# A change to a kernel

A Trainium2 kernel in raw Bass. Each change is traced through the code before it is run; then its result is given, and at the end why.

## The inputs

From the reference program:

~~~python
kernel_name = 'mk_metaformer_d2_conv_nchw128_r4_c515b0'
~~~

The reference program's inputs, by name, type and shape:

~~~text
x: float32 [4, 32, 28, 28]
L0_conv_w_shift1: float32 [32, 32, 1, 1]
L0_conv_w_add1: float32 [32, 32, 1, 1]
L0_conv_bn1_gamma: float32 [32]
L0_conv_bn1_beta: float32 [32]
L0_conv_bn1_mean: float32 [32]
L0_conv_bn1_var: float32 [32]
L0_conv_w_shift2: float32 [32, 32, 3, 3]
L0_conv_w_add2: float32 [32, 32, 3, 3]
L0_conv_bn2_gamma: float32 [32]
L0_conv_bn2_beta: float32 [32]
L0_conv_bn2_mean: float32 [32]
L0_conv_bn2_var: float32 [32]
L0_ffn_ffn_w1: float32 [33, 19, 32, 128]
L0_ffn_ffn_b1: float32 [33, 19, 128]
L0_ffn_ffn_w2: float32 [33, 19, 128, 32]
L0_ffn_ffn_b2: float32 [33, 19, 32]
L0_ffn_wq: float32 [33, 19, 32, 32]
L0_ffn_wk: float32 [33, 19, 32, 32]
L0_ffn_wv: float32 [33, 19, 32, 32]
L0_ffn_wo: float32 [33, 19, 32, 32]
L0_ffn_attn_mask: bool [33, 19]
L0_ffn_ffn_mask: bool [33, 19]
L1_conv_w1: float32 [32, 32, 3, 3]
L1_conv_b1: float32 [32]
L1_conv_w2: float32 [32, 32, 3, 3]
L1_conv_b2: float32 [32]
L1_conv_s_in: float32 [1]
L1_conv_s_a1: float32 [1]
L1_conv_s_a2: float32 [1]
L1_ffn_sigma: float32 [16]
L1_ffn_phi: float32 [1024, 16]
L1_ffn_M_u: float32 [4, 3, 32, 32]
L1_ffn_M_phi_plus: float32 [4, 16, 32, 32]
L1_ffn_M_phi_minus: float32 [4, 16, 32, 32]
L1_ffn_log_weights: float32 [4]
L1_ffn_gumbel: float32 [4]
~~~

## The kernel

This version passes the check below. Parts that the changes do not touch are left out, as marked.

~~~python
from contextlib import ExitStack, contextmanager
import concourse.bass as bass
from concourse import mybir
F32 = mybir.dt.float32
BF16 = mybir.dt.bfloat16
I32 = mybir.dt.int32
U32 = mybir.dt.uint32
U8 = mybir.dt.uint8
ALU = mybir.AluOpType
ACT = mybir.ActivationFunctionType
AX = mybir.AxisListType
ds = bass.ds
P = 128
NIMG, C, SIDE = 4, 32, 28
T = SIDE * SIDE
QU = T // 4
HT = T // 2
HROWS = SIDE // 2
PS_ = SIDE + 2
PADF = 904
NB, NOPS, HID = 33, 19, 128
# ... lines 22 to 24 left out
QT, NQ = 112, 7
NK = 16
NPH = T // 2
LE, LO = NPH + 127, NPH + 128
MAGIC = 12582912.0
SCALE = float(C) ** -0.5
SEGS = [(0, 49, 3), (49, 98, 2), (98, 196, 1), (196, 392, 0)]
PC = dict(g=0, be=2, mu=4, va=6, cb=8, sc=10, lw=13, gu=17, sg=21, n=25)
_c, CC = 0, {}
for _n, _w in (("bones", 128), ("vsel", 32), ("spread", 512), ("eps5", 1), ("eps6", 1), ("head", 0), ("ident", 128), ("nident", 128), ("sel1", 256), ("sel2", 256), ("corr", 128),
               ("perm", 128), ("zero", 128), ("ones", 128), ("dsel", 128), ("dmask", 1),
               ("iota", 4), ("blk4", NB), ("opw", NOPS)):
# ... lines 37 to 72 stand in the diff
    with e.Fori(0, STEPS[0]):
        with e.If(e.snap(code, min_val=0, max_val=4 * NB + 7) > 0):
            with e.Fori(0, STEPS[1]):
                with e.If(e.snap(code, min_val=0, max_val=4 * NB + 7) > 0):
# ... lines 77 to 83 left out
def build(nc, x, par, con, ws1, wa1c, wa1r, ws2, wa2c, wa2r, amt, fmt, fwa, fwb, aw,
          cw1, cw2, phe, pho, mpp, mpm, mu, out):
    with ExitStack() as ctx:
        def sb(name, shape, dt=F32):
            return ctx.enter_context(nc.sbuf_tensor(name, shape, dt))
# ... lines 89 to 111 stand in the diff
        W1R = sb("W1R", [P, HID + 1]); W1B = sb("W1B", [P, 4, HID]); W2S = sb("W2S", [P, C + 1])
# ... lines 113 to 129 stand in the diff
            a = CC[name]
            return CON[0:rows, a:a + (w or P)]
        def par_(name, i=0, w=1):
            return PAR[:, PC[name] + i:PC[name] + i + w]
        def half(ap, h):
            return ap[:, h * HT:(h + 1) * HT]
        def quarter(ap, q):
            return ap[:, q * QU:(q + 1) * QU]
        def rows(ap, h, dh=0, dw=0):
            v = ap[:, 0:PS_ * PS_].rearrange("p (a b) -> p a b", a=PS_)
            return v[:, h * HROWS + dh:h * HROWS + dh + HROWS, dw:dw + SIDE]
        def bank(b, w=HT, rows_=slice(0, P)):
# ... lines 142 to 158 stand in the diff
            "wmx_part wmx_rows wmx_row wmx_bc q_sc q_chain cq_chain cq_done x2_ready q_xin cc_done cv_relu cv_q x3_ready "
            "wexp w_soft w_chain sg_ready d_chain d_ready ar_done ut_done ut_ready urv_ready u_done uev_act uev_dve mix_done y_ready stored"
        ).split()}
        ctx.enter_context(nc.allow_non_contiguous_dma("weights' rows are short"))
        block = ctx.enter_context(nc.Block())
# ... lines 164 to 176 stand in the diff
            sp.dma_start(MPM[:, :, :], mpm).then_inc(s["mst_in"], 16)
            for b in range(NIMG):
                sp.dma_start(MUR[32 * b:32 * b + 32, :, :], mu).then_inc(s["mst_in"], 16)
# ... lines 180 to 185 stand in the diff
            raw = sp.alloc_register("sp_raw")
            sp.load(raw, KINT[0:1, 0:1], bass_reorder=False)
            sp.reg_mov(code, sp.snap(raw) & (OPW - 1))
            chosen = sp.alloc_register("sp_chosen")
            sp.reg_mov(chosen, 1)
            with active_steps(sp, code) as c:
# ... lines 192 to 205 left out
                sp.sem_inc(s["sp_woke"], 1)
# ... lines 207 to 210 left out
            sp.dma_start(out, Y1[:, :]).then_inc(s["stored"], 16)
            sp.wait_ge(s["stored"], 16)
        @block.gpsimd
        def _(g):
            hd = CC["head"]
# ... lines 216 to 227 stand in the diff
                chain += 1
                ins.then_inc(s["d_chain"], 1)
                g.wait_ge(s["d_chain"], chain)
            g.wait_ge(s["mst_in"], 16 * 6)
# ... lines 232 to 251 left out
            g.wait_ge(s["cw_in"], 32)
            cq = 0
            def qlink(ins):
                nonlocal cq
                cq += 1
                ins.then_inc(s["cq_chain"], 1)
                g.wait_ge(s["cq_chain"], cq)
            for i, (src, dst) in enumerate(((CW1, CQ1), (CW2, CQ2))):
                qlink(g.tensor_scalar(src[:, :], src[:, :], QS[:, 2 + i:3 + i], -128.0, ALU.mult, ALU.max))
                qlink(g.tensor_scalar(src[:, :], src[:, :], 127.0, MAGIC, ALU.min, ALU.add))
                g.tensor_scalar(dst[:, :], src[:, :], -MAGIC, None, ALU.add).then_inc(s["cq_done"], 1)
# ... lines 263 to 280 stand in the diff
                for h in range(2):
                    a.wait_ge(s["ln_cent"], 2 * k + h + 1)
                    a.activation(half(SQ, h), half(XC, h), ACT.Square).then_inc(s["ln_sq"], 1)
# ... lines 284 to 330 stand in the diff
            norm(1, "eps5")
            a.wait_ge(s["decided"], 1)
# ... lines 333 to 395 left out
            for i in range(2):
                for h in range(2):
                    a.wait_ge(s["cc_done"], 2 * i + h + 1)
                    a.activation(half(SQ, h), bank(4 + h), ACT.Relu, bias=QS[:, 10 + i:11 + i],
                                 scale=QS[:, 8 + i:9 + i]).then_inc(s["cv_relu"], 1)
            norm(3, "eps5")
            a.wait_ge(s["zeroed"], 6)
            for h in range(2):
                a.wait_ge(s["ln_out"], 6 + h + 1)
                lo = h * HT
                a.activation(URV[:, 1024 - lo - HT:1024 - lo], UPZ[:, 2 + lo + HT - 1:2 + lo - 1:-1],
                             ACT.Copy).then_inc(s["urv_ready"], 1)
            a.wait_ge(s["ut_done"], 1)
            a.activation(UT[:, 0:4, :], PS[:, 4, 0:512].rearrange("p (i m) -> p i m", i=4), ACT.Copy).then_inc(s["ut_ready"], 1)
            for u in range(0, 64, 2):
                a.wait_ge(s["u_done"], u + 1)
                if u >= 8:
                    a.wait_ge(s["mix_done"], u // 4 - 1)
                a.activation(UEV[:, u % 8, :], bank(u % 6), ACT.Copy).then_inc(s["uev_act"], 1)
# ... lines 415 to 420 stand in the diff
                    v.tensor_tensor(half(XC, h), half(src, h), bank(h), ALU.subtract).then_inc(s["ln_cent"], 1)
                v.wait_ge(s["ln_sd"], k + 1)
                v.reciprocal(RSC[:, :], SDC[:, :]).then_inc(s["ln_rs"], 1)
                for h in range(2):
                    v.wait_ge(s["ln_bc"], 2 * k + h + 1)
                    v.tensor_tensor(dst(h), half(XC, h), bank(h), ALU.mult).then_inc(s["ln_out"], 1)
            nw = 0
            def wl(ins):
                nonlocal nw
                nw += 1
# ... lines 431 to 437 stand in the diff
            wl(v.tensor_scalar(WSM[:, 4:8], WSM[:, 0:4], WSM[:, 13:14], None, ALU.subtract))
            v.memset(WSM[:, 16:24], -1.0).then_inc(s["bn_chain"], 1)
            v.wait_ge(s["x_in"], 16)
# ... lines 441 to 478 stand in the diff
                nonlocal nk
                nk += 1
                ins.then_inc(s["key_chain"], 1)
# ... lines 482 to 509 left out
            v.wait_ge(s["cw_in"], 32)
            v.tensor_reduce(WMX[:, 0:1], CW1[:, :], AX.X, ALU.max, apply_absolute_value=True).then_inc(s["wmx_part"], 1)
            v.tensor_reduce(WMX[:, 1:2], CW2[:, :], AX.X, ALU.max, apply_absolute_value=True).then_inc(s["wmx_part"], 1)
            v.wait_ge(s["wexp"], 1)
            v.wait_ge(s["con_in"], 16)
            wl(v.reciprocal(WSM[:, 14:15], WSM[:, 12:13]))
            wl(v.tensor_scalar(WSM[:, 16:20], WSM[:, 8:12], WSM[:, 14:15], None, ALU.mult))
            wl(v.max(MX8[:, :], WSM[:, 16:24]))
            wl(v.max_index(WIX[:, :], MX8[:, :], WSM[:, 16:24]))
            wl(v.tensor_copy(WSM[:, 15:16], WIX[:, 0:1]))
# ... lines 520 to 572 stand in the diff
            norm(1, X1, lambda h: half(H, h))
            def decide(count):
                v.wait_ge(s["row_done"], count)
                row = PS[0:1, 6, 0:NOPS]
# ... lines 577 to 595 left out
            with active_steps(v, code) as c:
# ... lines 597 to 645 left out
                with v.If((c & 2) > 0):
# ... lines 647 to 652 left out
                    for u in range(1, 8, 2):
                        v.wait_ge(s["ffn_h1"], k * 8 + (u + 1))
                        v.tensor_scalar(HIDT[:, u, :], bank(u % 4), B1S, 0.0, ALU.add, ALU.max).then_inc(s["hid_dve"], 1)
                    v.wait_ge(s["ffn_out"], k * 2 + 2)
                    v.tensor_scalar(half(H, 1), bank(5), B2S, None, ALU.add).then_inc(s["ffn_h"], 1)
# ... lines 658 to 663 left out
                v.reg_mov(code, v.snap(code) & (OPW - 1))
            norm(2, X, lambda h: half(XN, h))
# ... lines 666 to 672 stand in the diff
                v.tensor_scalar(rows(XQP, h, 1, 1), grid(half(SD, h)), -MAGIC, None, ALU.add).then_inc(s["q_xin"], 1)
            for h in range(2):
                v.wait_ge(s["cv_relu"], h + 1)
                hold(half(SQ, h), QS[:, 5:6], 0.0, 255.0, half(XC, h))
                v.tensor_scalar(rows(HQP, h, 1, 1), grid(half(XC, h)), -MAGIC, None, ALU.add).then_inc(s["cv_q"], 1)
            for h in range(2):
# ... lines 679 to 681 left out
                v.scalar_tensor_tensor(half(X1, h), half(RS, h), par_("sc", 2), half(X, h), ALU.mult, ALU.add).then_inc(s["x3_ready"], 1)
# ... lines 683 to 698 left out
        def _(t):
            def mm(out_, lhsT, rhs, start=True, stop=True):
                return t.matmul(out_, lhsT, rhs, start=start, stop=stop, skip_group_check=True)
# ... lines 702 to 704 left out
            def spread(h, to):
                for q in (2 * h, 2 * h + 1):
                    last = mm(PS[:, to + h, QU * (q % 2):QU * (q % 2) + QU], con_("spread", 512)[:, P * q:P * q + P], RSC[:, :])
                return last
            def norm(k, src, ready=None):
# ... lines 710 to 716 left out
                for q in range(4):
                    t.wait_ge(s["ln_sq"], 2 * k + q // 2 + 1)
                    last = mm(PS[32 * q:32 * q + 32, 2, 0:QU], con_("vsel", C), quarter(SQ, q))
                last.then_inc(s["ln_var"], 1)
# ... lines 721 to 723 left out
                    spread(h, 0).then_inc(s["ln_bc"], 1)
            t.wait_ge(s["idle_src"], 1)
# ... lines 726 to 781 stand in the diff
                mm(PS[0:1, 6, 0:32], H[:, 0:1], con_("ident", 32)).then_inc(s["row_done"], 1)
                keep_warm(WARM["choice"])
# ... lines 784 to 791 left out
            with active_steps(t, code) as c:
                keep_warm(WARM["weights"])
                with t.If((c & 1) > 0):
# ... lines 795 to 800 left out
                    for j in range(NQ):
                        last = mm(PS[0:QT, 6 + j // 4, P * (j % 4):P * (j % 4) + P], H[:, QT * j:QT * j + QT], W4B[:, 2, :])
                    last.then_inc(s["v_proj"], 1)
                    t.wait_ge(s["keys_done"], k + 1)
                    def scores(b, j):
# ... lines 806 to 812 left out
                        for h in range(2):
                            last = mm(PS[0:QT, pr + h, 0:HT], KEYS[:, QT * j:QT * j + QT], half(QZ[:, b, :], h))
                        last.then_inc(s["st_done"], 1)
                    def maxima_transposed(b):
                        t.wait_ge(s["top_step"], k * 24 + (6 * b + 6))
                        for j in range(NQ):
                            last = mm(PS[0:QT, 2 + j // 4, QT * (j % 4):QT * (j % 4) + QT], TOP[0:QT, QT * j:QT * j + QT],
                                      con_("ident", QT, QT))
                        last.then_inc(s["top_tr"], 1)
                    def maxima_spread(b):
# ... lines 823 to 828 left out
                        for lo in (0, 112, 224, 336, 392, 448, 560, 672):
                            j, h = lo // QT, lo // HT
                            n = min(QT * (j + 1), HT if lo < HT else T) - lo
                            last = mm(PS[0:QT, 4 + h, lo - HT * h:lo - HT * h + n], SMX[0:QT, j:j + 1].to_broadcast([QT, QT]),
                                      con_("nident", QT, QT)[:, lo - QT * j:lo - QT * j + n])
                        last.then_inc(s["mrow_done"], 1)
                    def weigh(b, pair):
# ... lines 836 to 841 left out
                        for h in range(2):
                            for w in range(2):
                                for e in range(2):
                                    j = 2 * pair + e
                                    if j < NQ:
                                        q = 64 * w + 32 * e
                                        last = mm(PS[q:q + 32, 6 + h, 0:HT],
# ... lines 849 to 874 left out
                    for b in range(NIMG):
                        for q in range(4):
                            last = mm(PS[32 * q:32 * q + 32, 4, 0:QU], con_("dsel")[:, 32 * b:32 * b + 32], quarter(AE[b], q),
                                      b == 0, b == 3)
                    last.then_inc(s["att_den"], 1)
                    for h in range(2):
                        for b in range(NIMG):
                            last = mm(PS[32 * b:32 * b + 32, h, 0:HT], W4B[:, 3, 0:C], half(AE[b], h))
# ... lines 883 to 980 left out
    con = np.zeros((P, CC["n"]), np.float32)
# ... lines 982 to 985 left out
    for c8 in range(8):
# ... lines 987 to 990 left out
        cg, b, c8 = r // 32, (r // 8) % 4, r % 8
# ... lines 992 to 1019 left out
    par = np.zeros((P, PC["n"]), np.float32)
# ... lines 1021 to 1029 left out
    ws2 = i["L0_conv_w_shift2"].reshape(C, C, 9).transpose(1, 2, 0)
# ... lines 1031 to 1046 left out
        "wa1c": np.tile(i["L0_conv_w_add1"].reshape(C, C).T, (NIMG, 1)),
        "wa1r": i["L0_conv_w_add1"].reshape(C, C)[co_of_r],
        "ws2": ws2r,
        "wa2c": np.tile(wa2.transpose(1, 2, 0).reshape(C, 9 * C), (NIMG, 1)),
# ... lines 1051 to 1071 left out
~~~

## The check

Each version is built for the chip and then run in the instruction-level simulator with its race detector on. The run must end, and the outputs must be finite and agree with the reference within bounds. A version can fail by a data race, a semaphore race, a deadlock, NaN or inf, wrong values, a read of memory that it has not written, or a refusal by the build. The simulator fills memory that was never written with NaN and refuses most reads of bytes that still belong to an earlier tile.

## Change 1, to the kernel above

~~~diff
--- before.py
+++ after.py
@@ -37,36 +37,14 @@
     CC[_n] = _c
     _c += _w
 CC["n"] = _c
-def on_scalar(c8, cg):
-    return (c8 + 2 * cg) % 8 in (0, 3, 6) or (c8, cg) == (5, 0)
-RG = 3
-DVE_BY = [0]
-ACT_BY = [0]
-for _c8 in range(8):
-    _a = sum(on_scalar(_c8, _g) for _g in range(4))
-    ACT_BY.append(ACT_BY[-1] + _a)
-    DVE_BY.append(DVE_BY[-1] + 4 - _a)
-KINDS = ((0, 1, 1, 0, 0, 0, 2), (0, 1, 1, 2, 1, 0, 0), (1, 0, 1, 0, 0, 2, 1), (2, 0, 0, 1, 1, 1, 0))
-def _row_plan():
-    units = []
-    for cg in range(4):
-        on_act = [c8 for c8 in range(8) if on_scalar(c8, cg)]
-        on_dve = [c8 for c8 in range(8) if not on_scalar(c8, cg)]
-        acts = [(c8, (dw,)) for dw in range(3) for c8 in on_act]
-        pairs = [(c8, (0, 1)) for c8 in on_dve[:3]]
-        ones = [(c8, (2,)) for c8 in on_dve[:3]] + [(c8, (dw,)) for dw in range(3) for c8 in on_dve[3:]]
-        units.append([(acts, ones, pairs)[KINDS[cg][p % 7]].pop(0) for p in range(21)])
-    return [[units[cg][p] for cg in range(4)] for p in range(21)]
-PLAN = _row_plan()
-GROUPS = len(PLAN)
-assert GROUPS % RG == 0
-DVE_ROW = [0]
-ACT_ROW = [0]
-for _units in PLAN:
-    _a = sum(on_scalar(_u[0], _g) for _g, _u in enumerate(_units))
-    ACT_ROW.append(ACT_ROW[-1] + _a)
-    DVE_ROW.append(DVE_ROW[-1] + 4 - _a)
-PAIRS = sum(len(_u[1]) == 2 for _units in PLAN for _u in _units)
+def on_scalar(c8, cg=0):
+    return c8 in (1, 4, 6)
+RG = 5
+CQ = 8
+NG = CQ + 9 * CQ
+ON_ACT = [on_scalar(g % CQ) for g in range(NG)]
+ACT_UPTO = [sum(ON_ACT[:g]) for g in range(NG + 1)]
+DVE_UPTO = [g - a for g, a in enumerate(ACT_UPTO)]
 @contextmanager
 def active_steps(e, code):
     assert STEPS[0] * STEPS[1] * STEPS[2] >= NB
@@ -89,23 +67,30 @@
         def sem(name):
             return ctx.enter_context(nc.semaphore(name))
         PS = ctx.enter_context(nc.psum_tensor("PS", [P, 8, 512], F32))
-        X = sb("X", [P, T]); XN = sb("XN", [P, T]); XC = sb("XC", [P, T]); SQ = sb("SQ", [P, T])
-        SD = sb("SD", [P, T]); RS = sb("RS", [P, T]); SDC = sb("SDC", [P, QU]); RSC = sb("RSC", [P, QU]); Y1 = sb("Y1", [P, T])
-        H1P = sb("H1P", [P, PADF]); Y2P = sb("Y2P", [P, PADF])
+        X = sb("X", [P, T]); XN = sb("XN", [P, T])
+        TMP = sb("TMP", [P, NIMG * PS_ * PS_])
+        XC, SQ, SD, RS = (TMP[:, n * T:n * T + T] for n in range(4))
+        SDC = sb("SDC", [P, QU]); RSC = sb("RSC", [P, QU]); Y1 = sb("Y1", [P, T])
+        H1P = sb("H1P", [P, PADF]); S2P = sb("S2P", [P, PADF])
+        Y2R = TMP[:, :].rearrange("p (b t) -> p b t", b=NIMG)
         X1 = sb("X1", [P, T]); HSUM = sb("H", [P, PS_ * SIDE]); H = HSUM[:, 0:T]
-        arena = sb("arena", [P, 2 * NQ * T])
-        RING = arena[:, 0:4 * RG * T].rearrange("p (n t) -> p n t", n=4 * RG)
+        pool_ = sb("pool_", [P, 2 * NQ * T + NK * (NPH + 1)])
+        RING = pool_[:, 0:RG * NIMG * T].rearrange("p (n b t) -> p n b t", n=RG, b=NIMG)
+        arena = pool_[:, 0:2 * NQ * T]
+        HO = pool_[:, 2 * NQ * T:].rearrange("p (k t) -> p k t", k=NK)
         SCR = arena[:, :].rearrange("p (n t) -> p n t", n=2 * NQ)
         HIDT = arena[:, 0:4 * T].rearrange("p (n t) -> p n t", n=8)
         UEV = arena[:, 0:4 * T].rearrange("p (n t) -> p n t", n=8)
-        HE = sb("HE", [P, NK, NPH]); HO = sb("HO", [P, NK, NPH + 1])
+        HE = sb("HE", [P, NK, NPH])
         QZ = sb("QZ", [P, 4, T])
+        Y1R = QZ
         PAR = sb("PAR", [P, PC["n"]]); CON = sb("CON", [P, CC["n"]])
-        WS1 = sb("WS1", [P, P]); WA1 = sb("WA1", [P, C]); WA1R = sb("WA1R", [P, C])
-        WS2 = sb("WS2", [P, 9, P]); WA2 = sb("WA2", [P, 9 * C]); WA2R = sb("WA2R", [P, 9 * C])
+        WS1 = sb("WS1", [P, P]); DMK = sb("DMK", [P, 1]); CORRN = sb("CORRN", [P, C])
+        WA1 = sb("WA1", [P, CQ]); WA1R = sb("WA1R", [P, C])
+        WS2 = sb("WS2", [P, 9, P]); WA2 = sb("WA2", [P, 9 * CQ]); WA2R = sb("WA2R", [P, 9 * C])
         BN = sb("BN", [P, 24])
         AMT = sb("AMT", [P, NOPS * NB], U8); FMT = sb("FMT", [P, NOPS * NB], U8)
-        AMF = XC[:, 0:NOPS * NB]; KEYT = sb("KEYT", [P, NOPS * NB])
+        AMF = HSUM[:, 0:NOPS * NB]; KEYT = sb("KEYT", [P, NOPS * NB])
         LOOK = sb("LOOK", [P, NOPS * NB]); NEXT = sb("NEXT", [P, NOPS]); CAND = sb("CAND", [P, NOPS]); MX8 = sb("MX8", [P, 8])
         KMAX = sb("KMAX", [P, 1]); PREV = sb("PREV", [P, 1])
         KINT = sb("KINT", [P, 1], I32); PINT = sb("PINT", [P, 1], I32)
@@ -113,17 +98,19 @@
         B1S = W2S[:, C:C + 1]; B2S = W1R[:, HID:HID + 1]
         W4R = sb("W4R", [P, 4, C]); W4B = sb("W4B", [P, 4, P])
         VT = sb("VT", [P, NQ, P]); SMX = sb("SMX", [P, NQ])
+        XS9 = Y1
+        UT = WS2[:, 0:8, :]
         KEYS = Y1; TOP = SD
         AE = [X, XN, XC, SQ]
         CW1 = sb("CW1", [P, 9 * P]); CW2 = sb("CW2", [P, 9 * P])
         CQ1 = sb("CQ1", [P, 9 * P], BF16); CQ2 = sb("CQ2", [P, 9 * P], BF16)
         XQP = H1P[:, 0:PADF // 2].bitcast(BF16); HQP = H1P[:, PADF // 2:PADF].bitcast(BF16)
+        WS1N = CQ2[:, 0:2 * C].bitcast(F32)
+        WS2N = CQ1[:, 0:9 * 2 * C].bitcast(F32).rearrange("p (k m) -> p k m", k=9)
         WMX = sb("WMX", [P, 2]); WRW = sb("WRW", [P, 2]); QS = sb("QS", [P, 24])
         MPP = sb("MPP", [P, 4, P]); MPM = sb("MPM", [P, 4, P]); MSC = sb("MSC", [P, 4, P])
         ASEG = sb("ASEG", [P, 2, 4, P]); MUR = sb("MUR", [P, 4, 96]); MUS = sb("MUS", [P, 4, 96])
         MUB = sb("MUB", [P, 12, P]); WSM = sb("WSM", [P, 48]); WIX = sb("WIX", [P, 8], U32)
-        UT = WS2[:, 0:8, :]
-        XS9 = RS
         UPZ = CW1[:, 0:2 + 1024]
         URV = CW2[:, 0:1024]
         def con_(name, w=None, rows=P):
@@ -142,17 +129,23 @@
             return PS[rows_, b, 0:w]
         def score_banks(b, j):
             return 0 if b and j == 0 else 2 * ((j + 1) % 2)
-        def window(dh, dw):
-            return Y2P[:, ds(dh * PS_ + dw, SIDE * PS_)].rearrange("p (a b) -> p a b", b=PS_)[:, :, 0:SIDE]
+        def window(tap):
+            v = Y2R.rearrange("p b (r c) -> p b r c", r=PS_)
+            return v[:, :, tap // 3:tap // 3 + SIDE, tap % 3:tap % 3 + SIDE]
+        def inner(b0, h, n=2):
+            v = Y2R.rearrange("p b (r c) -> p b r c", r=PS_)
+            return v[:, b0:b0 + n, 1 + h * HROWS:1 + h * HROWS + HROWS, 1:1 + SIDE]
         def grid(ap):
             return ap.rearrange("p (a b) -> p a b", b=SIDE)
-        SEL = {True: con_("sel1", 256).rearrange("p (c m) -> p c m", c=8),
-               False: con_("sel2", 256).rearrange("p (c m) -> p c m", c=8)}
+        SEL = {True: con_("sel1", 256).rearrange("p (c m) -> p c m", c=CQ),
+               False: con_("sel2", 256).rearrange("p (c m) -> p c m", c=CQ)}
+        def by_image(src, n, c0=0, w=None):
+            return [(slice(32 * b, 32 * b + 32), bass.AP(src.tensor, c0 + 8 * n * b, [[32 * n, 4], [n, 8], [1, w or n]])) for b in range(NIMG)]
         s = {n: sem(n) for n in (
-            "sp_woke idle_src x_low_in x_in par_in con_in wa1_in w_a_in sum_in mask_in ws2_in cw_in strip_in mst_in "
+            "sp_woke idle_src corr_in ws_rep x_low_in x_in par_in con_in wa1_in w_a_in sum_in mask_in ws2_in cw_in strip_in mst_in "
             "ln_mean ln_cent ln_sq ln_var ln_sd ln_rs ln_bc ln_out con_head "
-            "bn_sd bn_ready bn_chain pads zeroed c1_done y1_ready ring_free dve_unit pair_part act_unit adder_done "
-            "h1_ready c2_done y2_ready xs9_ready xs9_chain h2_ready perm_done x1_tmp x1_ready "
+            "bn_sd bn_ready bn_chain pads zeroed c1_done y1_ready ring_free dve_unit act_unit adder_done "
+            "h1_ready c2_done y2_ready s2_done s2_ready xs9_ready xs9_chain h2_ready x1_tmp x1_ready "
             "key_chain key_ready row_done decided "
             "ffn_wa ffn_wb att_w ffn_diag ffn_h1 hid_act hid_dve ffn_out ffn_h att_diag wo_diag att_proj keys_done qz_act qz_dve v_proj v_done "
             "st_done score_cp top_step top_tr smax_done mrow_done less_max exp_done pv_done ae_done att_den att_rs att_bc att_wo att_num att_h "
@@ -164,13 +157,23 @@
         @block.sync
         def _(sp):
             sp.dma_start(half(X, 0), half(x, 0)).then_inc(s["x_in"], 16)
-            sp.dma_start(PAR[:, :], par).then_inc(s["par_in"], 16)
-            sp.dma_start(WS1[:, :], ws1).then_inc(s["wa1_in"], 16)
-            sp.dma_start(WA1[:, :], wa1c).then_inc(s["wa1_in"], 16)
-            sp.dma_start(WA1R[:, :], wa1r).then_inc(s["sum_in"], 16)
-            sp.dma_start(WA2R[:, :], wa2r).then_inc(s["sum_in"], 16)
-            sp.dma_start(WS2[:, :, :], ws2).then_inc(s["ws2_in"], 16)
-            sp.dma_start(WA2[:, :], wa2c).then_inc(s["w_a_in"], 16)
+            for q, rows_ in by_image(par, PC["n"], 0, PC["cb"]):
+                sp.dma_start(PAR[q, 0:PC["cb"]], rows_).then_inc(s["par_in"], 16)
+            sp.dma_start(PAR[:, PC["cb"]:], par[:, PC["cb"]:]).then_inc(s["par_in"], 16)
+            sp.dma_start(WS1N, bass.AP(ws1.tensor, 0, [[C * P + C, NIMG], [P, C], [1, C]])).then_inc(s["wa1_in"], 16)
+            sp.dma_start(WA1[:, :], bass.AP(wa1c.tensor, 0, [[CQ, 4], [C, C], [1, CQ]])).then_inc(s["wa1_in"], 16)
+            for q, rows_ in by_image(con, CC["n"], CC["dmask"], 1):
+                sp.dma_start(DMK[q, :], rows_).then_inc(s["sum_in"], 16)
+            for q, rows_ in by_image(wa1r, C):
+                sp.dma_start(WA1R[q, :], rows_).then_inc(s["sum_in"], 16)
+            for q, rows_ in by_image(wa2r, 9 * C):
+                sp.dma_start(WA2R[q, :], rows_).then_inc(s["sum_in"], 16)
+            for b in range(NIMG):
+                for g in range(4):
+                    sp.dma_start(WS2N[32 * b + 8 * g:32 * b + 8 * g + 8, :, :],
+                                 bass.AP(ws2.tensor, (32 * g + 8 * b) * 9 * P + C * b, [[9 * P, 8], [P, 9], [1, C]])).then_inc(s["ws2_in"], 16)
+            for q in range(4):
+                sp.dma_start(WA2[32 * q:32 * q + 32, :], bass.AP(wa2c.tensor, CQ * q, [[9 * C, C], [C, 9], [1, CQ]])).then_inc(s["w_a_in"], 16)
             sp.dma_start(AMT[0:1, :], amt).then_inc(s["mask_in"], 16)
             sp.dma_start(FMT[0:1, :], fmt).then_inc(s["mask_in"], 16)
             sp.dma_start(MPP[:, :, :], mpp).then_inc(s["mst_in"], 16)
@@ -180,6 +183,7 @@
             sp.dma_start(CW1[:, :], cw1).then_inc(s["cw_in"], 16)
             sp.dma_start(CW2[:, :], cw2).then_inc(s["cw_in"], 16)
             sp.dma_start(HE[:, :, :], bass.AP(phe.tensor, 0, [[1, P], [LE, NK], [1, NPH]])).then_inc(s["strip_in"], 16)
+            sp.wait_ge(s["adder_done"], 2)
             sp.dma_start(HO[:, :, :], bass.AP(pho.tensor, 0, [[1, P], [LO, NK], [1, NPH + 1]])).then_inc(s["strip_in"], 16)
             sp.wait_ge(s["decided"], 1)
             code = sp.alloc_register("sp_code"); which = sp.alloc_register("sp_which")
@@ -216,12 +220,29 @@
             g.dma_start(CON[:, 0:hd], con[:, 0:hd]).then_inc(s["con_head"], 16)
             g.dma_start(CON[:, hd:], con[:, hd:]).then_inc(s["con_in"], 16)
             g.memset(H1P[:, :], 0.0).then_inc(s["pads"], 1)
-            g.memset(Y2P[:, :], 0.0).then_inc(s["pads"], 1)
+            g.memset(S2P[:, :], 0.0).then_inc(s["pads"], 1)
+            g.wait_ge(s["wa1_in"], 32)
+            g.tensor_copy(WS1[:, :].rearrange("p (n m) -> p n m", n=4),
+                          WS1N.unsqueeze(1).to_broadcast([P, 4, C])).then_inc(s["ws_rep"], 1)
+            g.wait_ge(s["con_in"], 16)
+            g.tensor_copy(CORRN[0:C, :].rearrange("p (a c) -> p a c", a=4),
+                          con_("corr").rearrange("p (a b c) -> p a b c", a=4, b=NIMG)[0:C, :, 0, :]).then_inc(s["corr_in"], 1)
+            g.wait_ge(s["ws2_in"], 256)
+            for tap in range(9):
+                g.tensor_copy(WS2[:, tap, :].rearrange("p (n m) -> p n m", n=4),
+                              WS2N[:, tap, :].unsqueeze(1).to_broadcast([P, 4, C])).then_inc(s["ws_rep"], 1)
             g.memset(W1B[:, :, :], 0.0).then_inc(s["zeroed"], 1)
             g.memset(W4B[:, :, :], 0.0).then_inc(s["zeroed"], 1)
             g.memset(MUB[:, :, :], 0.0).then_inc(s["zeroed"], 1)
+            g.wait_ge(s["ln_out"], 2)
+            edge = Y2R.rearrange("p b (r c) -> p b r c", r=PS_)
+            for e in (edge[:, :, 0, :], edge[:, :, PS_ - 1, :], edge[:, :, 1:1 + SIDE, 0], edge[:, :, 1:1 + SIDE, PS_ - 1]):
+                g.memset(e, 0.0).then_inc(s["pads"], 1)
+            g.wait_ge(s["adder_done"], 1)
             g.memset(QZ[:, :, :], 0.0).then_inc(s["zeroed"], 1)
             g.wait_ge(s["zeroed"], 4)
+            g.wait_ge(s["adder_done"], 2)
+            g.memset(H1P[:, :], 0.0).then_inc(s["pads"], 1)
             chain = 0
             def link(ins):
                 nonlocal chain
@@ -263,18 +284,6 @@
             g.wait_ge(s["cq_done"], 2)
             g.memset(UPZ, 0.0).then_inc(s["zeroed"], 1)
             g.memset(URV, 0.0).then_inc(s["zeroed"], 1)
-            g.wait_ge(s["y2_ready"], 2)
-            g.memset(H1P[:, :], 0.0).then_inc(s["pads"], 1)
-            y2 = Y2P[:, 0:PS_ * PS_].rearrange("p (a b) -> p a b", a=PS_)
-            hs = HSUM[:, :].rearrange("p (a b) -> p a b", a=PS_)
-            g.tensor_tensor(hs, y2[:, :, 0:SIDE], y2[:, :, 1:1 + SIDE], ALU.add).then_inc(s["xs9_chain"], 1)
-            g.wait_ge(s["xs9_chain"], 1)
-            g.tensor_tensor(hs, hs, y2[:, :, 2:2 + SIDE], ALU.add).then_inc(s["xs9_chain"], 1)
-            g.wait_ge(s["xs9_chain"], 2)
-            xs = grid(XS9[:, :])
-            g.tensor_tensor(xs, hs[:, 0:SIDE, :], hs[:, 1:1 + SIDE, :], ALU.add).then_inc(s["xs9_chain"], 1)
-            g.wait_ge(s["xs9_chain"], 3)
-            g.tensor_tensor(xs, xs, hs[:, 2:2 + SIDE, :], ALU.add).then_inc(s["xs9_ready"], 1)
         @block.scalar
         def _(a):
             def norm(k, eps):
@@ -284,47 +293,50 @@
                 a.wait_ge(s["ln_var"], k + 1)
                 a.activation(SDC[:, :], bank(2, QU), ACT.Sqrt, bias=con_(eps, 1)).then_inc(s["ln_sd"], 1)
             a.dma_start(half(X, 1), half(x, 1)).then_inc(s["x_low_in"], 16)
-            a.wait_ge(s["par_in"], 16)
+            a.wait_ge(s["par_in"], 80)
             a.wait_ge(s["con_head"], 16)
             a.activation(BN[:, 0:2], par_("va", 0, 2), ACT.Sqrt, bias=con_("eps5", 1)).then_inc(s["bn_sd"], 1)
             a.activation(WSM[:, 36:40], par_("sg", 0, 4), ACT.Sqrt).then_inc(s["sg_ready"], 1)
             a.wait_ge(s["sg_ready"], 1)
             a.activation(WSM[:, 40:44], WSM[:, 36:40], ACT.Sqrt).then_inc(s["sg_ready"], 1)
             norm(0, "eps6")
-            a.wait_ge(s["c1_done"], 1)
-            a.activation(half(Y1, 0), bank(4), ACT.Copy).then_inc(s["y1_ready"], 1)
-            a.wait_ge(s["y1_ready"], 2)
+            for h in range(2):
+                a.wait_ge(s["c1_done"], h + 1)
+                a.activation(Y1R[:, 0:2, h * HT:h * HT + HT], PS[:, h:h + 3:2, 0:HT], ACT.Copy).then_inc(s["y1_ready"], 1)
+            a.wait_ge(s["y1_ready"], 4)
             a.wait_ge(s["wa1_in"], 32)
-            for g in range(8):
-                slot = g % RG
-                if g >= RG:
-                    a.wait_ge(s["ring_free"], g - RG + 1)
-                for cg in range(4):
-                    if on_scalar(g, cg):
-                        co = 8 * cg + g
-                        a.activation(RING[:, 4 * slot + cg, :], Y1[:, :], ACT.Abs, bias=WA1[:, co:co + 1],
-                                     scale=-1.0).then_inc(s["act_unit"], 1)
+            for g in range(CQ):
+                if ON_ACT[g]:
+                    if g >= RG:
+                        a.wait_ge(s["ring_free"], g - RG + 1)
+                    a.activation(RING[:, g % RG, :, :], Y1R[:, :, :], ACT.Abs, bias=WA1[:, g:g + 1],
+                                 scale=-1.0).then_inc(s["act_unit"], 1)
             a.wait_ge(s["adder_done"], 1)
             a.wait_ge(s["bn_ready"], 1)
-            a.wait_ge(s["pads"], 2)
+            a.wait_ge(s["pads"], 1)
             for h in range(2):
                 a.activation(rows(H1P, h, 1, 1), grid(bank(6 + h)), ACT.Relu, bias=BN[:, 10:11],
                              scale=BN[:, 8:9]).then_inc(s["h1_ready"], 1)
             a.wait_ge(s["w_chain"], 2)
             a.activation(WSM[:, 8:12], WSM[:, 4:8], ACT.Exp, accum_out=WSM[:, 12:13]).then_inc(s["wexp"], 1)
             a.activation(WSM[:, 44:45], con_("eps6", 1), ACT.Sqrt)
-            a.wait_ge(s["c2_done"], 1)
-            a.activation(rows(Y2P, 0, 1, 1), grid(bank(4)), ACT.Copy).then_inc(s["y2_ready"], 1)
-            a.wait_ge(s["y2_ready"], 2)
-            a.wait_ge(s["w_a_in"], 16)
-            with a.Fori(0, 3) as dh:
-                for p, units in enumerate(PLAN):
-                    a.wait_ge(s["ring_free"], dh * GROUPS + (8 + p - RG + 1))
-                    for cg, (c8, dws) in enumerate(units):
-                        if on_scalar(c8, cg):
-                            a.activation(grid(RING[:, 4 * ((8 + p) % RG) + cg, :]), window(dh, dws[0]), ACT.Abs,
-                                         bias=WA2[:, ds(dh * 96 + (32 * dws[0] + 8 * cg + c8), 1)],
-                                         scale=-1.0).then_inc(s["act_unit"], 1)
+            a.wait_ge(s["pads"], 6)
+            for h in range(2):
+                a.wait_ge(s["c2_done"], h + 1)
+                a.activation(inner(0, h), PS[:, 4 * h:4 * h + 2, 0:HT].rearrange("p b (r c) -> p b r c", r=HROWS),
+                             ACT.Copy).then_inc(s["y2_ready"], 1)
+            a.wait_ge(s["y2_ready"], 4)
+            a.wait_ge(s["w_a_in"], 64)
+            for n in range(9 * CQ):
+                g = CQ + n
+                if n == CQ:
+                    for h in range(2):
+                        a.wait_ge(s["s2_done"], h + 1)
+                        a.activation(rows(S2P, h, 1, 1), grid(bank(4 + h)), ACT.Copy).then_inc(s["s2_ready"], 1)
+                if ON_ACT[g]:
+                    a.wait_ge(s["ring_free"], g - RG + 1)
+                    a.activation(RING[:, g % RG, :, :].rearrange("p b (r c) -> p b r c", r=SIDE), window(n // CQ), ACT.Abs,
+                                 bias=WA2[:, n:n + 1], scale=-1.0).then_inc(s["act_unit"], 1)
             a.wait_ge(s["adder_done"], 2)
             for h in range(2):
                 a.activation(half(SQ, h), bank(6 + h), ACT.Relu, bias=BN[:, 11:12], scale=BN[:, 9:10]).then_inc(s["h2_ready"], 1)
@@ -415,6 +427,24 @@
         @block.vector
         def _(v):
             nln = 0
+            nb = 2
+            def bl(ins):
+                nonlocal nb
+                nb += 1
+                ins.then_inc(s["bn_chain"], 1)
+                v.wait_ge(s["bn_chain"], nb)
+            def batch_norms():
+                v.wait_ge(s["sum_in"], 16 * 12)
+                v.tensor_reduce(BN[:, 2:3], WA1R[:, :], AX.X, ALU.add)
+                bl(v.tensor_reduce(BN[:, 3:4], WA2R[:, :], AX.X, ALU.add))
+                v.wait_ge(s["bn_sd"], 1)
+                bl(v.reciprocal(BN[:, 4:6], BN[:, 0:2]))
+                bl(v.tensor_tensor(BN[:, 6:8], BN[:, 4:6], par_("g", 0, 2), ALU.mult))
+                v.tensor_scalar(BN[:, 8:10], BN[:, 6:8], -1.0, None, ALU.mult)
+                v.wait_ge(s["con_in"], 16)
+                bl(v.scalar_tensor_tensor(BN[:, 12:14], BN[:, 2:4], DMK[:, 0:1], par_("mu", 0, 2), ALU.mult, ALU.subtract))
+                bl(v.tensor_tensor(BN[:, 14:16], BN[:, 12:14], BN[:, 6:8], ALU.mult))
+                v.tensor_tensor(BN[:, 10:12], BN[:, 14:16], par_("be", 0, 2), ALU.add).then_inc(s["bn_ready"], 1)
             def norm(k, src, dst, dst_free=None):
                 for h in range(2):
                     v.wait_ge(s["ln_mean"], 2 * k + h + 1)
@@ -431,7 +461,7 @@
                 ins.then_inc(s["w_chain"], 1)
                 v.wait_ge(s["w_chain"], nw)
             v.memset(XC[:, 0:QU], 0.0).then_inc(s["idle_src"], 1)
-            v.wait_ge(s["par_in"], 16)
+            v.wait_ge(s["par_in"], 80)
             wl(v.tensor_tensor(WSM[:, 0:4], par_("lw", 0, 4), par_("gu", 0, 4), ALU.add))
             v.tensor_reduce(WSM[:, 13:14], WSM[:, 0:4], AX.X, ALU.max).then_inc(s["bn_chain"], 1)
             v.wait_ge(s["bn_chain"], 1)
@@ -441,38 +471,19 @@
             v.wait_ge(s["x_low_in"], 16)
             norm(0, X, lambda h: half(XN, h))
             v.wait_ge(s["bn_chain"], 2)
-            nb = 2
-            def bl(ins):
-                nonlocal nb
-                nb += 1
-                ins.then_inc(s["bn_chain"], 1)
-                v.wait_ge(s["bn_chain"], nb)
-            def batch_norms():
-                v.wait_ge(s["sum_in"], 32)
-                v.tensor_reduce(BN[:, 2:3], WA1R[:, :], AX.X, ALU.add)
-                bl(v.tensor_reduce(BN[:, 3:4], WA2R[:, :], AX.X, ALU.add))
-                v.wait_ge(s["bn_sd"], 1)
-                bl(v.reciprocal(BN[:, 4:6], BN[:, 0:2]))
-                bl(v.tensor_tensor(BN[:, 6:8], BN[:, 4:6], par_("g", 0, 2), ALU.mult))
-                v.tensor_scalar(BN[:, 8:10], BN[:, 6:8], -1.0, None, ALU.mult)
-                bl(v.scalar_tensor_tensor(BN[:, 12:14], BN[:, 2:4], con_("dmask", 1), par_("mu", 0, 2), ALU.mult, ALU.subtract))
-                bl(v.tensor_tensor(BN[:, 14:16], BN[:, 12:14], BN[:, 6:8], ALU.mult))
-                v.tensor_tensor(BN[:, 10:12], BN[:, 14:16], par_("be", 0, 2), ALU.add).then_inc(s["bn_ready"], 1)
-            v.wait_ge(s["c1_done"], 2)
-            v.tensor_copy(half(Y1, 1), bank(5)).then_inc(s["y1_ready"], 1)
-            v.wait_ge(s["y1_ready"], 2)
+            for h in range(2):
+                v.wait_ge(s["c1_done"], h + 1)
+                v.tensor_copy(Y1R[:, 2:4, h * HT:h * HT + HT], PS[:, 4 + h:7 + h:2, 0:HT]).then_inc(s["y1_ready"], 1)
+            v.wait_ge(s["y1_ready"], 4)
             v.wait_ge(s["wa1_in"], 32)
-            for g in range(8):
-                slot = g % RG
-                if g == 4:
+            for g in range(CQ):
+                if g == 5:
                     batch_norms()
-                if g >= RG:
-                    v.wait_ge(s["ring_free"], g - RG + 1)
-                for cg in range(4):
-                    if not on_scalar(g, cg):
-                        co = 8 * cg + g
-                        v.tensor_scalar(RING[:, 4 * slot + cg, :], Y1[:, :], WA1[:, co:co + 1], None,
-                                        ALU.max).then_inc(s["dve_unit"], 1)
+                if not ON_ACT[g]:
+                    if g >= RG:
+                        v.wait_ge(s["ring_free"], g - RG + 1)
+                    v.tensor_scalar(RING[:, g % RG, :, :], Y1R[:, :, :], WA1[:, g:g + 1], None,
+                                    ALU.max).then_inc(s["dve_unit"], 1)
             v.wait_ge(s["mask_in"], 32)
             nk = 0
             def kl(ins):
@@ -520,53 +531,70 @@
             wl(v.tensor_scalar(WSM[:, 28:32], con_("iota", 4), WSM[:, 15:16], None, ALU.is_equal))
             wl(v.tensor_tensor(WSM[:, 32:36], WSM[:, 28:32], WSM[:, 16:20], ALU.subtract))
             v.tensor_tensor(WSM[:, 24:28], WSM[:, 32:36], WSM[:, 16:20], ALU.add).then_inc(s["w_soft"], 1)
-            v.wait_ge(s["wmx_rows"], 1)
-            v.tensor_reduce(WRW[0:1, :], PS[0:1, 0, 0:256].rearrange("p (a b) -> p a b", a=2), AX.X, ALU.max).then_inc(s["wmx_row"], 1)
-            v.wait_ge(s["wmx_bc"], 1)
+            v.wait_ge(s["pads"], 6)
+            for h in range(2):
+                v.wait_ge(s["c2_done"], h + 1)
+                v.tensor_copy(inner(2, h), PS[:, 4 * h + 2:4 * h + 4, 0:HT].rearrange("p b (r c) -> p b r c", r=HROWS)).then_inc(s["y2_ready"], 1)
             nq = 0
             def ql(ins):
                 nonlocal nq
                 nq += 1
                 ins.then_inc(s["q_chain"], 1)
                 v.wait_ge(s["q_chain"], nq)
-            ql(v.tensor_scalar(QS[:, 0:2], PS[:, 1, 0:2], 1.0 / 127.0, None, ALU.mult))
-            v.reciprocal(QS[:, 2:4], QS[:, 0:2]).then_inc(s["q_sc"], 1)
-            ql(v.reciprocal(QS[:, 4:7], par_("sc", 0, 3)))
-            ql(v.tensor_tensor(QS[:, 8:10], QS[:, 0:2], par_("sc", 0, 2), ALU.mult))
-            ql(v.reciprocal(QS[:, 12:14], QS[:, 8:10]))
-            ql(v.tensor_tensor(QS[:, 14:16], par_("cb", 0, 2), QS[:, 12:14], ALU.mult))
-            ql(v.tensor_scalar(QS[:, 14:16], QS[:, 14:16], -2.0 ** 31, 2.0 ** 31, ALU.max, ALU.min))
-            ql(v.tensor_scalar(QS[:, 16:18], QS[:, 14:16], MAGIC, -MAGIC, ALU.add, ALU.add))
-            ql(v.tensor_tensor(QS[:, 18:20], QS[:, 14:16], QS[:, 14:16], ALU.mult))
-            ql(v.tensor_scalar(QS[:, 18:20], QS[:, 18:20], 2.0 ** 44, None, ALU.is_lt))
-            ql(v.tensor_tensor(QS[:, 16:18], QS[:, 16:18], QS[:, 14:16], ALU.subtract))
-            ql(v.tensor_tensor(QS[:, 16:18], QS[:, 16:18], QS[:, 18:20], ALU.mult))
-            ql(v.tensor_tensor(QS[:, 16:18], QS[:, 16:18], QS[:, 14:16], ALU.add))
-            ql(v.tensor_tensor(QS[:, 10:12], QS[:, 16:18], QS[:, 8:10], ALU.mult))
-            v.wait_ge(s["c2_done"], 2)
-            v.tensor_copy(rows(Y2P, 1, 1, 1), grid(bank(5))).then_inc(s["y2_ready"], 1)
-            v.wait_ge(s["y2_ready"], 2)
-            v.wait_ge(s["w_a_in"], 16)
-            with v.Fori(0, 3) as dh:
-                done = 0
-                for p, units in enumerate(PLAN):
-                    v.wait_ge(s["ring_free"], dh * GROUPS + (8 + p - RG + 1))
-                    mine = [(cg, u) for cg, u in enumerate(units) if not on_scalar(u[0], cg)]
-                    for cg, (c8, dws) in sorted(mine, key=lambda m: -len(m[1][1])):
-                        ins = v.tensor_scalar(grid(RING[:, 4 * ((8 + p) % RG) + cg, :]), window(dh, dws[0]),
-                                              WA2[:, ds(dh * 96 + (32 * dws[0] + 8 * cg + c8), 1)], None, ALU.max)
-                        ins.then_inc(s["dve_unit" if len(dws) == 1 else "pair_part"], 1)
-                    for cg, (c8, dws) in mine:
-                        if len(dws) == 2:
-                            done += 1
-                            v.wait_ge(s["pair_part"], dh * PAIRS + done)
-                            unit = grid(RING[:, 4 * ((8 + p) % RG) + cg, :])
-                            v.scalar_tensor_tensor(unit, window(dh, dws[1]),
-                                                   WA2[:, ds(dh * 96 + (32 * dws[1] + 8 * cg + c8), 1)], unit,
-                                                   ALU.max, ALU.add).then_inc(s["dve_unit"], 1)
-            for h in range(2):
-                v.wait_ge(s["perm_done"], h + 1)
-                v.tensor_tensor(half(XC, h), bank(4 + h), half(XN, h), ALU.add).then_inc(s["x1_tmp"], 1)
+            def widest():
+                v.wait_ge(s["wmx_rows"], 1)
+                v.tensor_reduce(WRW[0:1, :], PS[0:1, 0, 0:256].rearrange("p (a b) -> p a b", a=2), AX.X, ALU.max).then_inc(s["wmx_row"], 1)
+            def scales():
+                v.wait_ge(s["wmx_bc"], 1)
+                ql(v.tensor_scalar(QS[:, 0:2], PS[:, 1, 0:2], 1.0 / 127.0, None, ALU.mult))
+                v.reciprocal(QS[:, 2:4], QS[:, 0:2]).then_inc(s["q_sc"], 1)
+                ql(v.reciprocal(QS[:, 4:7], par_("sc", 0, 3)))
+                ql(v.tensor_tensor(QS[:, 8:10], QS[:, 0:2], par_("sc", 0, 2), ALU.mult))
+                ql(v.reciprocal(QS[:, 12:14], QS[:, 8:10]))
+                ql(v.tensor_tensor(QS[:, 14:16], par_("cb", 0, 2), QS[:, 12:14], ALU.mult))
+            y2 = S2P[:, 0:PS_ * PS_].rearrange("p (a b) -> p a b", a=PS_)
+            hs = HSUM[:, :].rearrange("p (a b) -> p a b", a=PS_)
+            xs = grid(XS9[:, :])
+            def box(step):
+                if step == 0:
+                    v.wait_ge(s["s2_ready"], 2)
+                    v.tensor_tensor(hs, y2[:, :, 0:SIDE], y2[:, :, 1:1 + SIDE], ALU.add).then_inc(s["xs9_chain"], 1)
+                else:
+                    v.wait_ge(s["xs9_chain"], step)
+                if step == 1:
+                    v.tensor_tensor(hs, hs, y2[:, :, 2:2 + SIDE], ALU.add).then_inc(s["xs9_chain"], 1)
+                if step == 2:
+                    v.tensor_tensor(xs, hs[:, 0:SIDE, :], hs[:, 1:1 + SIDE, :], ALU.add).then_inc(s["xs9_chain"], 1)
+                if step == 3:
+                    v.tensor_tensor(xs, xs, hs[:, 2:2 + SIDE, :], ALU.add).then_inc(s["xs9_ready"], 1)
+            def biases():
+                ql(v.tensor_scalar(QS[:, 14:16], QS[:, 14:16], -2.0 ** 31, 2.0 ** 31, ALU.max, ALU.min))
+                ql(v.tensor_scalar(QS[:, 16:18], QS[:, 14:16], MAGIC, -MAGIC, ALU.add, ALU.add))
+                ql(v.tensor_tensor(QS[:, 18:20], QS[:, 14:16], QS[:, 14:16], ALU.mult))
+                ql(v.tensor_scalar(QS[:, 18:20], QS[:, 18:20], 2.0 ** 44, None, ALU.is_lt))
+                ql(v.tensor_tensor(QS[:, 16:18], QS[:, 16:18], QS[:, 14:16], ALU.subtract))
+                ql(v.tensor_tensor(QS[:, 16:18], QS[:, 16:18], QS[:, 18:20], ALU.mult))
+                ql(v.tensor_tensor(QS[:, 16:18], QS[:, 16:18], QS[:, 14:16], ALU.add))
+                ql(v.tensor_tensor(QS[:, 10:12], QS[:, 16:18], QS[:, 8:10], ALU.mult))
+            v.wait_ge(s["y2_ready"], 4)
+            v.wait_ge(s["w_a_in"], 64)
+            for n in range(9 * CQ):
+                g = CQ + n
+                if n == 20:
+                    widest()
+                if n == 32:
+                    scales()
+                if n == 44:
+                    biases()
+                if n in (14, 26, 38, 50):
+                    box((n - 14) // 12)
+                if not ON_ACT[g]:
+                    v.wait_ge(s["ring_free"], g - RG + 1)
+                    v.tensor_scalar(RING[:, g % RG, :, :].rearrange("p b (r c) -> p b r c", r=SIDE), window(n // CQ),
+                                    WA2[:, n:n + 1], None, ALU.max).then_inc(s["dve_unit"], 1)
+            for h in range(2):
+                v.wait_ge(s["h2_ready"], h + 1)
+                v.tensor_tensor(half(XC, h), half(SQ, h), half(XN, h), ALU.add).then_inc(s["x1_tmp"], 1)
                 v.wait_ge(s["x1_tmp"], h + 1)
                 v.scalar_tensor_tensor(half(X1, h), half(XC, h), 0.0, half(X, h), ALU.max, ALU.add).then_inc(s["x1_ready"], 1)
             v.wait_ge(s["x1_ready"], 2)
@@ -666,7 +694,7 @@
             def hold(src, recip, low, high, tmp):
                 ql(v.tensor_scalar(tmp, src, recip, low, ALU.mult, ALU.max))
                 ql(v.tensor_scalar(tmp, tmp, high, MAGIC, ALU.min, ALU.add))
-            v.wait_ge(s["pads"], 3)
+            v.wait_ge(s["pads"], 7)
             for h in range(2):
                 v.wait_ge(s["ln_out"], 4 + h + 1)
                 hold(half(XN, h), QS[:, 4:5], -128.0, 127.0, half(SD, h))
@@ -726,56 +754,59 @@
             keep_warm(WARM["inputs"], XC)
             t.wait_ge(s["con_head"], 16)
             norm(0, X)
-            t.wait_ge(s["wa1_in"], 32)
+            t.wait_ge(s["ws_rep"], 1)
             for h in range(2):
                 t.wait_ge(s["ln_out"], h + 1)
-                mm(bank(4 + h), WS1[:, :], half(XN, h)).then_inc(s["c1_done"], 1)
-            def group(c8s, slot):
+                for b in range(NIMG):
+                    q = slice(32 * b, 32 * b + 32)
+                    last = mm(bank(2 * b + h), WS1[q, :], half(XN, h)[q, :])
+                last.then_inc(s["c1_done"], 1)
+            def group(g):
+                t.wait_ge(s["dve_unit"], DVE_UPTO[g + 1])
+                t.wait_ge(s["act_unit"], ACT_UPTO[g + 1])
                 for h in range(2):
-                    for cg in range(4):
-                        last = mm(PS[32 * cg:32 * cg + 32, 6 + h, 0:HT], SEL[on_scalar(c8s[cg], cg)][:, c8s[cg], :],
-                                  half(RING[:, 4 * slot + cg, :], h), start=False, stop=False)
-                return last
+                    for b in range(NIMG):
+                        last = mm(PS[32 * b:32 * b + 32, 6 + h, 0:HT], SEL[ON_ACT[g]][:, g % CQ, :], half(RING[:, g % RG, b, :], h), False, False)
+                last.then_inc(s["ring_free"], 1)
             t.wait_ge(s["con_in"], 16)
-            t.wait_ge(s["y1_ready"], 2)
-            for h in range(2):
-                mm(bank(6 + h), con_("corr"), half(Y1, h))
-            for g in range(8):
-                t.wait_ge(s["dve_unit"], DVE_BY[g + 1])
-                t.wait_ge(s["act_unit"], ACT_BY[g + 1])
-                last = group([g] * 4, g % RG)
-                last.then_inc(s["ring_free"], 1)
+            t.wait_ge(s["y1_ready"], 4)
+            t.wait_ge(s["corr_in"], 1)
+            for h in range(2):
+                for b in range(NIMG):
+                    mm(PS[32 * b:32 * b + 32, 6 + h, 0:HT], CORRN[0:C, :], half(Y1R[0:C, b, :], h), True, False)
+            for g in range(CQ):
+                group(g)
             mm(PS[0:1, 5, 500:501], CON[:, 0:1], CON[:, 0:1]).then_inc(s["adder_done"], 1)
-            t.wait_ge(s["ws2_in"], 16)
+            t.wait_ge(s["ws_rep"], 10)
             for h in range(2):
                 for tap in range(9):
                     if h == 0 and tap in (0, 6):
                         t.wait_ge(s["h1_ready"], tap // 6 + 1)
-                    if h and tap == 2:
-                        t.wait_ge(s["wmx_part"], 2)
-                        for i in range(2):
-                            last = mm(PS[0:1, 0, 128 * i:128 * i + 128], WMX[:, i:i + 1], con_("ident"))
-                        last.then_inc(s["wmx_rows"], 1)
-                    if h and tap == 5:
-                        t.wait_ge(s["wmx_row"], 1)
-                        mm(PS[:, 1, 0:2], con_("ones", P, 1), WRW[0:1, :]).then_inc(s["wmx_bc"], 1)
-                    last = mm(grid(bank(4 + h)), WS2[:, tap, :], rows(H1P, h, tap // 3, tap % 3), tap == 0, tap == 8)
+                    for b in range(NIMG):
+                        q = slice(32 * b, 32 * b + 32)
+                        last = mm(grid(bank(4 * h + b)), WS2[q, tap, :], rows(H1P, h, tap // 3, tap % 3)[q], tap == 0, tap == 8)
                 last.then_inc(s["c2_done"], 1)
-            t.wait_ge(s["y2_ready"], 2)
-            for h in range(2):
-                mm(grid(bank(6 + h)), con_("zero"), rows(Y2P, h, 1, 1))
-            with t.Fori(0, 3) as dh:
-                for p, units in enumerate(PLAN):
-                    t.wait_ge(s["dve_unit"], dh * DVE_ROW[GROUPS] + (DVE_BY[8] + DVE_ROW[p + 1]))
-                    t.wait_ge(s["act_unit"], dh * ACT_ROW[GROUPS] + (ACT_BY[8] + ACT_ROW[p + 1]))
-                    group([c8 for c8, _ in units], (8 + p) % RG).then_inc(s["ring_free"], 1)
+            t.wait_ge(s["y2_ready"], 4)
+            for h in range(2):
+                for b in range(NIMG):
+                    last = mm(grid(PS[32 * b:32 * b + 32, 4 + h, 0:HT]), CORRN[0:C, :], inner(b, h, 1)[0:C, 0, :, :])
+                last.then_inc(s["s2_done"], 1)
+            for h in range(2):
+                mm(bank(6 + h), con_("zero"), half(Y1R[:, 0, :], h), True, False)
+            for n in range(9 * CQ):
+                if n == 8:
+                    t.wait_ge(s["wmx_part"], 2)
+                    for i in range(2):
+                        last = mm(PS[0:1, 0, 128 * i:128 * i + 128], WMX[:, i:i + 1], con_("ident"))
+                    last.then_inc(s["wmx_rows"], 1)
+                if n == 26:
+                    t.wait_ge(s["wmx_row"], 1)
+                    mm(PS[:, 1, 0:2], con_("ones", P, 1), WRW[0:1, :]).then_inc(s["wmx_bc"], 1)
+                group(CQ + n)
             t.wait_ge(s["xs9_ready"], 1)
             for h in range(2):
-                last = mm(bank(6 + h), con_("corr"), half(XS9, h), start=False, stop=False)
+                last = mm(bank(6 + h), con_("ident"), half(XS9, h), False, False)
             last.then_inc(s["adder_done"], 1)
-            for h in range(2):
-                t.wait_ge(s["h2_ready"], h + 1)
-                mm(bank(4 + h), con_("perm"), half(SQ, h)).then_inc(s["perm_done"], 1)
             norm(1, X1, "x1_ready")
             t.wait_ge(s["ln_out"], 4)
             def token_row():
~~~

### Trace

1. Hunks in order.
- Plan tables: `RG = 5`, `CQ = 8`, `NG = 80`, ON_ACT, ACT_UPTO and DVE_UPTO replace PLAN.
- Buffers: TMP holds XC, SQ, SD, RS and also Y2R; pool_ holds RING, arena and HO; Y1R = QZ; S2P replaces Y2P; AMF moves to HSUM; DMK and CORRN are new.
- Aliases: XS9 = Y1; WS1N and WS2N lie in CQ2 and CQ1.
- Helpers and semaphores: window, inner and by_image; corr_in, ws_rep, s2_done and s2_ready.
- sync: split loads, and HO is held for adder_done 2.
- gpsimd: replication copies, edge memsets, waits around the QZ and H1P memsets; the box sum is removed.
- scalar and vector: Y1R copies, ring loops, Y2R copies, the S2P copy, and the box sum on vector.
- tensor: per-image convolutions over all eight banks, group(g), S2 matmuls, and a zero matmul on Y1R.

2. Space. Words per partition:
- X and XN 1568, TMP 3600, SDC and RSC 392, Y1 784, H1P and S2P 1808, X1 784, HSUM 840, pool_ 10976 + 6288 = 17264: 27040.
- HE 6272, QZ 3136, PAR 25, CON 2139: 38612.
- Convolution weights, DMK, CORRN and BN 1737: 40349.
- Masks and key buffers up to PINT 1618: 41967.
- W1R, W1B, W2S 674, W4R and W4B 640, VT and SMX 903, CW1 and CW2 2304, CQ1 and CQ2 1152: 47640.
- WMX, WRW, QS 28, MPP to MSC 1536, ASEG 1024, MUR and MUS 768, MUB 1536, WSM and WIX 56: 52588.

That is 210352 bytes against about 208 KiB. The about 2,500 bytes left cover small padding.

3. Load counts. par_in: 4 + 1 DMAs, 80. sum_in: 4 + 4 + 4 = 12, waited at `16 * 12`. ws2_in: 16 DMAs, 256. w_a_in: 4, 64. Each wait asks for its full total, so partial DMA increments cannot satisfy one early.

4. First convolution banks. `bank(2 * b + h)`: h=0 gives 0, 2, 4, 6; h=1 gives 1, 3, 5, 7. Scalar reads `PS[:, h:h + 3:2]` (0, 2, then 1, 3) and vector reads 4, 6, then 5, 7, each after its c1_done. Bank 0 held the broadcast that vector consumed before ln_out 1, and bank 1 the one before ln_out 2. Bank 2's variance was read by scalar before ln_sd. The four row tiles write four different banks, which meets the PSUM rule about row tiles.

5. Ring. g=0 is a vector unit (DVE_UPTO[1]=1, ACT_UPTO[1]=0); g=1 is a scalar unit. At g=5, slot 0 needs ring_free 1. In the middle, g=40 needs ring_free 36, while tensor needs DVE_UPTO[41]=26 and ACT_UPTO[41]=15, both consistent with five vector and three scalar units per eight. The last, g=79, uses slot 4 after ring_free 75, and tensor waits 50 and 30. Both engines consume g in ascending order, so no cycle appears. RING uses 15680 of pool_'s 17264 words and overlaps HO; the HO DMA waits adder_done 2, after every ring read.

6. Second convolution. h=0 fills banks 0 to 3 and h=1 fills 4 to 7. Scalar's H1 reads of banks 6 and 7 finish before h1_ready 2, waited at h=0, tap 6. Scalar takes banks 0, 1 and 4, 5; vector takes 2, 3 and 6, 7, giving y2_ready 4. After that tensor writes banks 4, 5 for S2 and 6, 7 for the zero start. No bank is still being read then.

7. TMP reuse. Do the edge memsets meet XC or SQ from norm 0? They wait ln_out 2, which follows vector's reads of XC and, through ln_bc, tensor's reads of SQ. Both Y2R writers wait pads 6 (two early memsets plus four edges). After adder_done 2, SQ may be rewritten because every window read fed a counted ring unit. This reuse is ordered.

8. CQ aliases. gpsimd's replication reads WS1N and WS2N; tensor waits ws_rep 10 before the second convolution, and gpsimd waits adder_done 2 before quantising. So the overwrites come after those reads. XS9 in Y1 is written by vector and read by tensor after xs9_ready.

9. Y1R, which is QZ. Its readers are the ring units for g below 8, the CORRN matmuls, and one late reader: `mm(bank(6 + h), con_("zero"), half(Y1R[:, 0, :], h), True, False)`. The writer is `g.memset(QZ[:, :, :], 0.0).then_inc(s["zeroed"], 1)`, released by `g.wait_ge(s["adder_done"], 1)`. That wait covers the early readers, since the adder_done matmul follows all eight groups on tensor. The late reader comes after adder_done 1, so the question is whether it waits for the memset.

10. Following tensor from adder_done 1: it waits ws_rep 10, h1_ready 1 and 2, then y2_ready 4, and reads QZ columns 0 to 783. ws_rep is complete before the QZ memset is issued. h1_ready comes from scalar after adder_done 1, bn_ready and pads 1. y2_ready comes from scalar and vector after c2_done and pads 6. The pads increments up to 6 are H1P, S2P and the four edges, all issued before the QZ memset; the seventh follows adder_done 2. None proves that the QZ memset is complete.

11. Could the memset be ordered the other way? It waits only for adder_done 1, met before the late matmul. Its completion raises zeroed; the printed waits are gpsimd's own `zeroed` 4 and scalar's `zeroed` 6, far later. Vector's key section has left-out lines, but nothing printed there connects to zeroed. The memset takes microseconds and the second convolution is long, but that gap is timing, not a semaphore. The Trainium skill's overview says engines run in parallel and synchronise only through semaphores. Zero weights would keep the product zero either way, yet the bytes are both read and written.

12. Remaining chains. The box steps at n=14, 26, 38, 50 wait s2_ready, which scalar supplies at n=8. `widest` at n=20 needs tensor's n=8 matmuls, after wmx_part, and tensor at n=26 needs wmx_row from it; vector can run to the ring's edge, so no hang follows. gpsimd's hold on adder_done 2 blocks only later quantisation.

13. Forecast: the gpsimd memset of QZ and tensor's zero-weight matmul on Y1R touch the same SBUF bytes with no ordering in either direction. The race detector should report this on any schedule, ahead of any value comparison. No competing fault was found.

Verdict before the run: it fails with a data race (chance of passing: 7 in 100).

### Result

The version failed with a data race.

~~~text
RaceCondition: Single-core race (core 0)
READ(QZ) without proper synchronization with prior op WRITE(QZ) which is Pool instruction #27, but this READ is only synchronized with Pool instructions through #26.
Prior Instruction I-250 :  PL Memset wait:S[adder_done]>=1 out=[dt.float32@QZ_set:[[3136, 128], [1, 3136]]] mode=Const constant=0  update:S[zeroed]++1
Current Instruction I-1955 :  PE Matmult out=[dt.float32@PS_set+3072:[[4096, 128], [1, 392]]] in=[dt.float32@QZ_set:[[3136, 128], [1, 392]], dt.float32@CON_set+1698:[[2139, 128], [1, 128]]] start_tensor_calc=True stop_tensor_calc=False tile_size=(128, 128) tile_position=(0, 0) 
~~~

## Trying a fix

Steps 9 to 11 found it: Pool #27, I-250, is the QZ memset; tensor's I-1955, 392 columns into offset 3072 (bank 6), is the h=0 zero matmul. Tensor must wait for `zeroed` 4, that memset's own count; its QZ writer is released by `adder_done` 1, already sent.

~~~diff
--- before.py
+++ after.py
@@ -793,4 +793,5 @@
                 last.then_inc(s["s2_done"], 1)
             for h in range(2):
+                t.wait_ge(s["zeroed"], 4)
                 mm(bank(6 + h), con_("zero"), half(Y1R[:, 0, :], h), True, False)
             for n in range(9 * CQ):
~~~

The fourth `zeroed` increment is the QZ memset's, so both zero matmuls then read completed zeros. No cycle follows: gpsimd's waits before that memset are on loads, `ln_out` 2 and `adder_done` 1, all supplied earlier. Increments 5 and 6 follow gpsimd's own wait for 4, so they are ordered after the counted ones. No space or count changes. The risk left is a second fault in the reused TMP, HSUM or pool_ bytes, where left-out lines also act. Chance of passing: 77 in 100.

The patched version passed the check.

The pass shows that the check finds no race on QZ any more and no second fault behind it; the patched version was not run on a chip. The patch cures the fault with an edge from the clear to the read. It gives up the overlap of the zero matmuls with the QZ memset. The other printed place is gpsimd's `g.wait_ge(s["adder_done"], 1)`: raised to 2, it would put the clear after the read. No run tested that.

## Why change 1 failed

Two engines that touch the same bytes, one of them writing, need an order made by semaphores between the two accesses, direct or through other engines, whatever value the read contributes. The rule comes from the message and, for engines joined only by semaphores, from the Trainium skill's architecture page.

Before the change QZ was a separate buffer, and the zero matmul read `rows(Y2P, h, 1, 1)` after `y2_ready`.

On a chip the matmul would meet finite Y1 copies or zeros and multiply them by weights named `zero`. The product would be zero either way, so likely only the checker objects; not run on a chip.

The trace in hindsight. Steps 9 to 11 decided it: the late zero matmul on QZ is not ordered against the memset.

Step 12 is false where it says "blocks only later quantisation". `g.wait_ge(s["adder_done"], 2)` also holds the second `g.memset(H1P[:, :], 0.0)`, the seventh `pads` increment that vector awaits, and the chained work after `mst_in`. No hang follows, as the patched version's pass shows. Its sentence on the box steps is also too wide: only the step at n=14 waits `s2_ready`, and the other three wait `xs9_chain`.

Recounted and right: 52588 words, 210352 bytes, about 2,500 left; 50 and 30 units; ring_free 36 and 75; sums 80, 192, 256 and 64.

Step 11 could not see the left-out vector lines for `zeroed`; the message settles that no order reached tensor. The build accepted the kernel, which settles space.

To carry over. When a buffer is renamed onto one that another engine later clears, list every read and write under the new name, including reads of operands multiplied by zero weights, and find the semaphore or chain of semaphores that orders each against the clear.
